# Rescheduling the feed-forward weight preparation and first-chunk gating across Pool, Scalar, Vector and Tensor engines

A Trainium2 kernel in raw Bass, reviewed for correctness before it was run.

## The reference

~~~python
import numpy as np
import jax
import jax.numpy as jnp
def _softmax(x, axis=-1):
    return jax.nn.softmax(x, axis=axis)
def _gelu(x):
    return jax.nn.gelu(x, approximate=True)
def _silu(x):
    return jax.nn.silu(x)
def _sigmoid(x):
    return jax.nn.sigmoid(x)
def _layernorm(x, axis=-1, eps=1e-05):
    m = jnp.mean(x, axis=axis, keepdims=True)
    v = jnp.var(x, axis=axis, keepdims=True)
    return (x - m) / jnp.sqrt(v + eps)
def _scatter_add(tgt, idx, src, axis=0):
    return tgt.at[idx].add(src)
def _segment_sum(src, seg, n):
    return jax.ops.segment_sum(src, seg, n)
kernel_name = 'mk_adaln_d1_jaxref_r8_d33931'
def setup_inputs(seed: int=0):
    np.random.seed(seed)
    _w = jnp.asarray
    def _L0_attn_setup():
        import jax, jax.numpy as jnp
        import numpy as np
        B, S, HID = (1, 512, 256)
        NH, NKV, D = (16, 4, 128)
        QPG = NH // NKV
        GROUP = (QPG + 2) * D
        TOTAL = NKV * GROUP
        key = jax.random.key(seed)
        k0, k1, k2 = jax.random.split(key, 3)
        x = jax.random.normal(k0, (B, S, HID), dtype=jnp.float32)
        weight_qkv = jax.random.normal(k1, (TOTAL, HID), dtype=jnp.float32) * 0.02
        weight_proj = jax.random.normal(k2, (HID, NH * D), dtype=jnp.float32) * 0.02
        return {'x': x, 'weight_qkv': weight_qkv, 'weight_proj': weight_proj}
    _L0_attn_in = _L0_attn_setup()
    def _L0_ffn_setup():
        import jax, jax.numpy as jnp
        import numpy as np
        HIDDEN = 256
        INTER = 1024
        SCALE = 64.0
        def fwht(x):
            orig_shape = x.shape
            n = orig_shape[-1]
            x = x.reshape(-1, n)
            h = 1
            while h < n:
                x = x.reshape(-1, n // (2 * h), 2, h)
                a, b = (x[:, :, 0, :], x[:, :, 1, :])
                x = jnp.stack([a + b, a - b], axis=2).reshape(-1, n)
                h *= 2
            return (x / jnp.sqrt(jnp.asarray(n, x.dtype))).reshape(orig_shape)
        key = jax.random.key(seed)
        ks = jax.random.split(key, 8)
        inp = jax.random.normal(ks[0], (4, 256, HIDDEN), dtype=jnp.float32)
        SU_ug = jnp.where(jax.random.bernoulli(ks[1], 0.5, (HIDDEN,)), 1.0, -1.0).astype(jnp.float32)
        SU_dp = jnp.where(jax.random.bernoulli(ks[2], 0.5, (INTER,)), 1.0, -1.0).astype(jnp.float32)
        Wscale_ug = jax.random.uniform(ks[3], (2 * INTER,), jnp.float32, 0.5, 1.5)
        Wscale_dp = jax.random.uniform(ks[4], (HIDDEN,), jnp.float32, 0.5, 1.5)
        W_up = jax.random.normal(ks[5], (INTER, HIDDEN), dtype=jnp.float32) * 0.02
        W_gate = jax.random.normal(ks[6], (INTER, HIDDEN), dtype=jnp.float32) * 0.02
        W_down = jax.random.normal(ks[7], (HIDDEN, INTER), dtype=jnp.float32) * 0.02
        return {'input': inp, 'SU_ug': SU_ug, 'SU_dp': SU_dp, 'Wscale_ug': Wscale_ug, 'Wscale_dp': Wscale_dp, 'W_up': W_up, 'W_gate': W_gate, 'W_down': W_down}
    _L0_ffn_in = _L0_ffn_setup()
    _L0_c = _w((lambda *s: np.random.randn(*s).astype(np.float32) * 0.05)(2, 256))
    _L0_wmod = _w((lambda *s: np.random.randn(*s).astype(np.float32) * 0.05)(256, 6 * 256) * 256 ** (-0.5))
    _d = {'L0_attn_x': _L0_attn_in['x'], 'L0_attn_weight_qkv': _L0_attn_in['weight_qkv'], 'L0_attn_weight_proj': _L0_attn_in['weight_proj'], 'L0_ffn_SU_ug': _L0_ffn_in['SU_ug'], 'L0_ffn_SU_dp': _L0_ffn_in['SU_dp'], 'L0_ffn_Wscale_ug': _L0_ffn_in['Wscale_ug'], 'L0_ffn_Wscale_dp': _L0_ffn_in['Wscale_dp'], 'L0_ffn_W_up': _L0_ffn_in['W_up'], 'L0_ffn_W_gate': _L0_ffn_in['W_gate'], 'L0_ffn_W_down': _L0_ffn_in['W_down'], 'L0_c': _L0_c, 'L0_wmod': _L0_wmod}
    _x0 = _d['L0_attn_x']
    _d['L0_attn_x'] = jax.random.normal(jax.random.fold_in(jax.random.key(seed), 1), (2, 1024, 256), dtype=_x0.dtype)
    del _x0
    return _d
def reference(L0_attn_x, L0_attn_weight_qkv, L0_attn_weight_proj, L0_ffn_SU_ug, L0_ffn_SU_dp, L0_ffn_Wscale_ug, L0_ffn_Wscale_dp, L0_ffn_W_up, L0_ffn_W_gate, L0_ffn_W_down, L0_c, L0_wmod):
    def _L0_attn_ref(x, weight_qkv, weight_proj):
        import jax, jax.numpy as jnp
        import numpy as np
        B, S, HID = (1, 512, 256)
        NH, NKV, D = (16, 4, 128)
        QPG = NH // NKV
        GROUP = (QPG + 2) * D
        TOTAL = NKV * GROUP
        b, s, _ = x.shape
        qkv = jnp.einsum('bsh,ph->bsp', x, weight_qkv).reshape(b, s, NKV, GROUP)
        q = qkv[..., :QPG * D].reshape(b, s, NKV, QPG, D)
        k = qkv[..., QPG * D:(QPG + 1) * D]
        v = qkv[..., (QPG + 1) * D:]
        scale = 1.0 / jnp.sqrt(jnp.float32(D))
        scores = jnp.einsum('bsgqd,btgd->bgqst', q, k) * scale
        causal = jnp.tril(jnp.ones((s, s), dtype=bool))
        scores = jnp.where(causal, scores, jnp.finfo(scores.dtype).min)
        attn = jax.nn.softmax(scores, axis=-1)
        out = jnp.einsum('bgqst,btgd->bsgqd', attn, v)
        out = out.reshape(b, s, NH * D)
        return jnp.einsum('bse,he->bsh', out, weight_proj)
    def _L0_ffn_ref(input, SU_ug, SU_dp, Wscale_ug, Wscale_dp, W_up, W_gate, W_down):
        import jax, jax.numpy as jnp
        import numpy as np
        HIDDEN = 256
        INTER = 1024
        SCALE = 64.0
        def fwht(x):
            orig_shape = x.shape
            n = orig_shape[-1]
            x = x.reshape(-1, n)
            h = 1
            while h < n:
                x = x.reshape(-1, n // (2 * h), 2, h)
                a, b = (x[:, :, 0, :], x[:, :, 1, :])
                x = jnp.stack([a + b, a - b], axis=2).reshape(-1, n)
                h *= 2
            return (x / jnp.sqrt(jnp.asarray(n, x.dtype))).reshape(orig_shape)
        n = SU_ug.shape[0]
        x = input.reshape(-1, n)
        x = fwht(x * SU_ug) / SCALE
        x_up = x @ W_up.T * (Wscale_ug[:INTER] * SCALE)
        x_gate = x @ W_gate.T * (Wscale_ug[INTER:] * SCALE)
        x = jax.nn.silu(x_gate) * x_up
        x = fwht(x * SU_dp) / SCALE
        x = x @ W_down.T * (Wscale_dp * SCALE)
        return x.reshape(input.shape)
    x = L0_attn_x
    mod = (_silu(L0_c) @ L0_wmod).reshape(L0_c.shape[0], 6, 1, -1)
    sa, ca, ga, sb, cb, gb = (mod[:, 0], mod[:, 1], mod[:, 2], mod[:, 3], mod[:, 4], mod[:, 5])
    ga = (2 * (ga >= 0) - 1) * jnp.maximum(jnp.abs(ga), 0.25)
    gb = (2 * (gb >= 0) - 1) * jnp.maximum(jnp.abs(gb), 0.25)
    h = _layernorm(x, axis=-1) * (1 + ca) + sa
    x = x + ga * _L0_attn_ref(h, L0_attn_weight_qkv, L0_attn_weight_proj)
    h = _layernorm(x, axis=-1) * (1 + cb) + sb
    x = x + gb * _L0_ffn_ref(h, L0_ffn_SU_ug, L0_ffn_SU_dp, L0_ffn_Wscale_ug, L0_ffn_Wscale_dp, L0_ffn_W_up, L0_ffn_W_gate, L0_ffn_W_down)
    return x
_drawn_inputs = setup_inputs
def setup_inputs(seed=0):
    import zlib
    import numpy as np
    out = dict(_drawn_inputs(seed))
    spreads = {}
    factors = {}
    for name, (base, spread) in spreads.items():
        noise = np.random.default_rng([zlib.crc32(name.encode()), seed]).standard_normal(out[name].shape)
        drawn = base * np.exp(spread * noise) if base else spread * noise
        out[name] = jnp.asarray(drawn.astype(out[name].dtype))
    for name, factor in factors.items():
        out[name] = (out[name] * factor).astype(out[name].dtype)
    return out
~~~

## The kernel before

This version passed the check below.

Parts that the change does not touch are left out, as marked.

~~~python
import numpy as np
import concourse.bass as bass
from concourse import mybir
from contextlib import ExitStack
F32 = mybir.dt.float32
F32R = mybir.dt.float32r
ALU = mybir.AluOpType
ACT = mybir.ActivationFunctionType
AX = mybir.AxisListType
P = 128
B, SEQ, HID = 2, 1024, 256
NKV, QPG, D = 4, 4, 128
INTER = 1024
KH = HID // P
NT = SEQ // P
NM = INTER // P
CH = 512
CT = CH // P
NC_B = SEQ // CH
LP = 2
QB = 32
NQ = P // QB
WIDE = SEQ + P
WHOLE = 1
NP = NT // LP
GW = (QPG + 1) * D
GV = 2 * D
NV = NT // 2
SCALE = float(D) ** -0.5
EPS = 1e-5
MASKED = -1e30
TURNS = B * NKV
NW = NT // 2
WINDOWS = [(NT - 1 - p, p) for p in range(NW)]
HEAD = 3
UNITS = []
for big, small in WINDOWS:
    UNITS += [(big, j) for j in range(HEAD)] + [(small, j) for j in range(small + 1)] + [(big, j) for j in range(HEAD, big + 1)]
NU = len(UNITS)
LAST = {i: max(n for n, u in enumerate(UNITS) if u[0] == i) for i in range(NT)}
SCORED = [i for pair in WINDOWS for i in pair]
FINISHED = [i for big, small in WINDOWS for i in (small, big)]
SA, CA, GA, SB, CB, GB = range(6)
QS = [[("q", h, half) for h in range(QPG)] for half in range(2)]
VS = [("v", 0, n) for n in range(NV)]
CHUNKS_FIRST = [("k", 0, 0)] + QS[0] + [("k", 0, 1)] + QS[1] + VS
CHUNKS_EVEN = [("k", 0, 0), ("k", 0, 1)] + QS[1] + VS + QS[0]
CHUNKS_ODD = [("k", 0, 0), ("k", 0, 1)] + QS[1] + QS[0]
LAG = 2
# ... lines 50 to 55 left out
CHUNKS_AT = [(4, 4, 3, 3), (3, 3, 2, 2)]
# ... lines 57 to 115 left out
                out += scores(t + 1, 0)[1:3]
            value()
        assert [i for _, i in due] == list(WINDOWS[-1][::-1])
    for n, i in enumerate(WINDOWS[-1][::-1]):
        out += [(TURNS - 1, "Y", i, 0), (TURNS - 1, "P", n, 0)]
    return out
WALK = walk()
TURNED = [(t, what, k) for t, what, n, _ in WALK for k in {"T": (n,), "L": (0,)}.get(what, ())]
PIECES = [0, 1, 4, 5, 2, 3]
FIRST = [("G", 0), ("P", 2), ("G", 1), ("D", 0), ("P", 3), ("G", 2), ("D", 1), ("P", 4), ("G", 3),
         ("D", 2), ("P", 5), ("G", 4), ("D", 3), ("L", 0), ("G", 5), ("D", 4), ("L", 1), ("G", 6), ("D", 5), ("L", 2),
         ("G", 7), ("L", 3), ("D", 6)]
def halves(i, h):
    n = i * P + (h + 1) * QB if i != WHOLE else (i + 1) * P
    return (2, n // 2) if n > CH else (1, n)
def build(nc, x_in, wqkv, wv, wproj, wmod, c_cols, wug, wdn, su_ug, su_dp, ws_ug, ws_dp, ident_in, mask_in, had_in, out):
    ctx = ExitStack()
    with ctx:
        def sb(name, shape, dt=F32):
            return ctx.enter_context(nc.sbuf_tensor(name, shape, dt))
        def sem(name):
            return ctx.enter_context(nc.semaphore(name))
# ... lines 138 to 216 left out
        psum = [ctx.enter_context(nc.psum_tensor(f"ps{n}", [P, 2 * CH], F32)) for n in range(4)]
        S = [psum[0], psum[1]]
        T = [psum[2][:, 0:CH], psum[2][:, CH:2 * CH]]
        X = [psum[3][:, 0:CH], psum[3][:, CH:2 * CH]]
        O = [X[(window(i) + (i < CT)) % 2] for i in range(NT)]
# ... lines 222 to 239 left out
        LN_SLOTS = [2, 1, 1]
# ... lines 241 to 257 left out
        PER_PE = {qkv_done: 12, s_done: 32, t_done: NU, pv_done: NU, y_done: NT}
        PER_ACT = {qkv_hi: 10, first_s: 1 + QPG, v_raw_s: 2, v_hi_s: 2, exp_done: 32, pth_done: NU, oh_done: NT}
        PER_DVE = {qkv_lo: 10, v_lo_s: 2, max_done: 32, ptl_done: NU, ol_done: NT, add_done: NT}
        PER_POOL = {prob_done: 32, rinv_done: 32}
# ... lines 262 to 314 left out
            if r == 1:
                return b * NKV + g, b * -NT + g * LP + NT, b * -1 + 1, b
            n = g * LN_SLOTS[r] + slot
            return n, r // 2 * NT + n * LP, r // 2, r // 2
        def sum_slot(piece):
            return piece - 4 if piece > 3 else 2 + piece % 2
        def halves_of(piece):
            return raw_sum[sum_slot(piece)], raw[piece][:, 1, :]
        W = [[S[1][:, 0:CH], S[1][:, CH:2 * CH]] if n == 1 else T for n in range(len(PIECES))]
        def g_slot(m):
            return 2 if m == NM - 1 else m % 2
        def ln_bank(r, b, g, slot):
            if r == 1:
                return ring(b * NKV + g, "L")
            return T[g % 2] if r == 2 else T[slot]
        block = ctx.enter_context(nc.Block())
        @block.sync
        def _(sp):
            for a in range(KH):
                sp.sem_inc(out_s[a], 16)
# ... lines 335 to 351 left out
            for t in range(TURNS):
# ... lines 353 to 362 left out
                if t % 2 and t + 1 < TURNS:
                    sp.wait_ge(wv_ready, (t + 1) // 2)
                    sp.dma_start(wv_raw[:, :, :], wv[(t + 1) // 2 % 2, :, :].rearrange("p (k n) -> p k n", k=KH)).then_inc(wvraw_s, 16)
            sp.wait_ge(v_lo_s, this(v_lo_s, TURNS - 1, 2))
            sp.dma_start(raw_down[:, :], wdn).then_inc(raw_s[4], 16)
            sp.dma_start(raw[0], wug[0, :, :].rearrange("p (k n) -> p k n", k=KH)).then_inc(raw_s[0], 16)
            sp.wait_ge(t_done, this(t_done, TURNS - 1, LAST[WINDOWS[2][0]] + 1))
            sp.dma_start(had_f, had_in.rearrange("p (a n) -> p a n", a=2)).then_inc(had_s, 16)
            for n in range(1, 4):
                done = [m for m, (i, j) in enumerate(UNITS) if window(i) % 2 == n // 2]
                sp.wait_ge(t_done, this(t_done, TURNS - 1, done[-1] + 1))
                sp.dma_start(raw[n], wug[n, :, :].rearrange("p (k n) -> p k n", k=KH)).then_inc(raw_s[n], 16)
            with sp.Fori(0, B * NC_B) as c:
# ... lines 376 to 382 left out
        def _(pool):
# ... lines 384 to 387 left out
            g_.memset(mone[:, :], -1.0)
            g_.memset(mhalf[:, :], -0.5).then_inc(pool_self, 1)
            def ln_rstd(r, b, g, slot):
                n = ln_step(r, b, g, slot)[0]
                pool.wait_ge(ln[r]["vare"], n + 1)
                g_.tensor_tensor(rstd[:, slot, :], vare[:, slot, :], mhalf[:, :], ALU.pow).then_inc(ln[r]["rstd"], 1)
            def ln_low(r, b, g, slot):
                n, block, _, _ = ln_step(r, b, g, slot)
                pool.wait_ge(ln[r]["hi"], n + LN_SLOTS[r] + 1)
                at = bass.ds(block * P, LP * P)
                g_.tensor_tensor(h_lo[:, :, at], h32[slot][:, :, :], h_hi[:, :, at].bitcast(F32), ALU.subtract).then_inc(ln[r]["lo"], 1)
            def split_w():
                g_.tensor_scalar(w_hi[:, :, :], w_raw[:, :, :], 1.0, 1.0, ALU.mult, ALU.mult).then_inc(w_hi_s, 1)
            def split_wv(t):
                pool.wait_ge(wvraw_s, (t // 2 + 1) * 16)
                if t:
                    pool.wait_ge(qkv_done, multiplied(t - 1, len(chunks(t - 1))))
                g_.tensor_scalar(wv_hi, wv_raw[:, :, :], 1.0, 1.0, ALU.mult, ALU.mult).then_inc(wv_hi_s, 1)
                pool.wait_ge(wv_hi_s, t // 2 + 1)
                g_.tensor_tensor(wv_lo, wv_raw[:, :, :], wv_hi.bitcast(F32), ALU.subtract).then_inc(wv_ready, 1)
            for r, slots in enumerate(LN_SLOTS):
                if r:
                    pool.sem_inc(ln[r]["lo"], slots)
            pool.wait_ge(pool_self, 1)
            for slot in range(2):
                ln_rstd(0, 0, 0, slot)
            for slot in range(2):
                ln_rstd(0, 0, 1, slot)
            def butterfly(stage):
                w = raw_dn
                if stage == 0:
                    pool.wait_ge(raw_s[4], 16)
                    g_.tensor_tensor(sum_dn, w[:, :, :, 0, :], w[:, :, :, 1, :], ALU.add)
                    g_.tensor_tensor(dif_dn, w[:, :, :, 0, :], w[:, :, :, 1, :], ALU.subtract).then_inc(fly_s, 1)
                else:
                    pool.wait_ge(fly_s, 1)
                    for one, z in enumerate((sum_dn, dif_dn)):
                        g_.tensor_tensor(w[:, 0, :, one, :], z[:, 0, :, :], z[:, 1, :, :], ALU.add)
                        last = g_.tensor_tensor(w[:, 1, :, one, :], z[:, 0, :, :], z[:, 1, :, :], ALU.subtract)
                    last.then_inc(fly_s, 1)
            def last_butterfly(n):
                a, b = raw[n][:, 0, :], raw[n][:, 1, :]
                pool.wait_ge(fly_s, 2)
                if n < 4:
                    pool.wait_ge(raw_s[n], 16)
                g_.tensor_tensor(raw_sum[sum_slot(n)], a, b, ALU.add)
                g_.tensor_tensor(b, a, b, ALU.subtract).then_inc(last_fly_s, 1)
            def split_piece(n):
                last_butterfly(PIECES[n])
                if n == 1:
                    pool.wait_ge(s_done, this(s_done, TURNS - 1, 32))
                if n < 4:
                    pool.wait_ge(last_fly_s, n + 1)
                    for k, z in enumerate(halves_of(PIECES[n])):
                        last = g_.tensor_scalar(raw_hi[n][:, k, :], z, 1.0, 1.0, ALU.mult, ALU.mult)
                    last.then_inc(rhi_s, 1)
                pool.wait_ge(rhi_s, n + 1)
                for k, z in enumerate(halves_of(PIECES[n])):
                    last = g_.tensor_tensor(raw_lo[n][:, k, :], z, raw_hi[n][:, k, :].bitcast(F32), ALU.subtract)
                last.then_inc(rlo_s, 1)
            def scale_wp(t):
                pool.wait_ge(gate_ok, 1)
                pool.wait_ge(wpraw_s, (t + 1) * 16)
                g_.tensor_tensor(wp_raw[:, :, :], wp_raw[:, :, :],
                                 ga_row[:, t // NKV:t // NKV + 1, :].to_broadcast([P, QPG, HID]), ALU.mult).then_inc(wp_scaled, 1)
            def split_wp(t):
                pool.wait_ge(y_done, this(y_done, t, 0))
                pool.wait_ge(wp_scaled, t + 1)
                pool.sem_inc(pool_gate, 1)
                g_.tensor_scalar(wp_hi[:, :, :], wp_raw[:, :, :], 1.0, 1.0, ALU.mult, ALU.mult).then_inc(wp_hi_s, 1)
                pool.wait_ge(wp_hi_s, t + 1)
                g_.tensor_tensor(wp_lo[:, :, :], wp_raw[:, :, :], wp_hi[:, :, :].bitcast(F32), ALU.subtract).then_inc(wp_ready, 1)
            def normalise(t, i, h):
                e = scored(i, h)
                at = place(i)
                pool.wait_ge(exp_done, this(exp_done, t, e))
                g_.tensor_tensor(rinv[:, at, h:h + 1], rsum[:, at, h:h + 1], mone[:, :], ALU.pow).then_inc(rinv_done, 1)
                pool.wait_ge(rinv_done, this(rinv_done, t, e))
                pool.sem_inc(pool_gate, 1)
                if i != WHOLE and i < CT and h < NQ - 1:
                    g_.memset(prob[:, window(i) % 2, h, i * P + (h + 1) * QB:(i + 1) * P], 0.0)
                g_.tensor_scalar(row(i, h), row(i, h), rinv[:, at, h:h + 1], 1.0, ALU.mult, ALU.mult).then_inc(prob_done, 1)
            for t, what, n, h in WALK:
                if what == "G":
                    pool.wait_ge(mods_read, 1)
                    for h in range(NQ - 1):
                        last = g_.memset(prob[:, :, h, WIDE - P + (h + 1) * QB:WIDE], 0.0)
# ... lines 475 to 481 left out
                if what == "W":
                    pool.wait_ge(wraw_s, (t + 2) * 16)
                    pool.wait_ge(qkv_done, multiplied(t, len(chunks(t))))
                    split_w()
                    pool.wait_ge(w_hi_s, t + 1)
                    g_.tensor_tensor(w_lo[:, :, :], w_raw[:, :, :], w_hi[:, :, :].bitcast(F32),
                                     ALU.subtract).then_inc(w_ready, 1)
                    if t % 2:
                        split_wv(t + 1)
                if what == "M":
                    split_wv(0)
                if what == "B" and n < 2:
                    butterfly(n)
                if what == "B" and n == 2:
                    split_piece(0)
                if what == "WM":
                    scale_wp(t)
                if what == "WP":
                    split_wp(t)
            for n in range(1, len(PIECES)):
                split_piece(n)
            ln_rstd(2, 0, 0, 0)
            for n in range(NP):
                if n + 1 < NP:
                    ln_rstd(2, 0, n + 1, 0)
                ln_low(2, 0, n, 0)
        @block.scalar
        def _(act):
            a_ = nc.scalar
            for s, n in PER_ACT.items():
                act.sem_inc(s, n)
            for r, slots in enumerate(LN_SLOTS):
                act.sem_inc(ln[r]["h32"], slots)
                act.sem_inc(ln[r]["hi"], slots)
            act.dma_start(ident[:, :], ident_in).then_inc(ident_s, 16)
            act.wait_ge(c_s, 16)
            a_.activation(sc[:, 1, :, :], sc[:, 0, :, :], ACT.Exp, scale=-1.0).then_inc(silu_e, 1)
            act.dma_start(su_u[:, :], su_ug).then_inc(small_s, 16)
            act.dma_start(su_d[:, :], su_dp).then_inc(small_s, 16)
            act.dma_start(ws_u[:, :], ws_ug).then_inc(small_s, 16)
            act.dma_start(ws_row[:, :], ws_dp).then_inc(small_s, 16)
            def ln_modulate(r, b, g, slot):
                n, block, batch, which = ln_step(r, b, g, slot)
                shift, gain = SA + 3 * which, CA + 3 * which
                act.wait_ge(ln[r]["lo"], n + 1)
                act.wait_ge(ln[r]["tr"], n + LN_SLOTS[r] + 1)
                for k in range(KH):
                    last = a_.activation(h32[slot][:, k, :], ln_bank(r, b, g, slot)[:, k * LP * P:(k + 1) * LP * P], ACT.Identity,
                                         scale=cols[:, bass.ds(gain, 1), k, bass.ds(batch, 1)].rearrange("p a b -> p (a b)"),
                                         bias=cols[:, bass.ds(shift, 1), k, bass.ds(batch, 1)].rearrange("p a b -> p (a b)"))
                last.then_inc(ln[r]["h32"], 1)
            act.wait_ge(wraw_s, 16)
            a_.activation(w_hi[:, :, :], w_raw[:, :, :], ACT.Copy).then_inc(w_first_s, 1)
            act.wait_ge(mod_ok, 1)
            for slot in range(2):
                ln_modulate(0, 0, 0, slot)
            def v_high(t):
                act.wait_ge(v_raw_s, this(v_raw_s, t // 2 * 2, NV))
                act.wait_ge(pv_done, this(pv_done, t, 0))
                for n in range(2):
                    a_.activation(v_hi[:, 4 * n:4 * n + 4, :], v_raw[:, t % 2, 4 * n:4 * n + 4, :], ACT.Copy).then_inc(v_hi_s, 1)
            def chunk(t, c):
                what, h, half = chunks(t)[c]
                act.wait_ge(qkv_done, multiplied(t, c + 1))
                span = slice(half * CH, (half + 1) * CH)
                if what == "v":
                    if half == 0:
                        act.wait_ge(v_lo_s, this(v_lo_s, t, 0))
                    a_.activation(v_raw[:, :, 2 * half:2 * half + 2, :],
                                  bank(t, c).rearrange("p (j g d) -> p g j d", j=2, g=2), ACT.Copy).then_inc(v_raw_s, 1)
                elif what == "k":
                    if half == 0:
                        a_.activation(k_first[:, :], bank(t, c)[:, 0:P], ACT.Copy).then_inc(first_s, 1)
                    a_.activation(k_hi[:, span], bank(t, c), ACT.Copy).then_inc(qkv_hi, 1)
                else:
                    if half == 0:
                        a_.activation(q_first[:, :, h, :], by_squares(bank(t, c)[:, 0:P]), ACT.Copy, scale=SCALE).then_inc(first_s, 1)
                    a_.activation(query_chunk(q_hi, h, half), by_squares(bank(t, c)), ACT.Copy, scale=SCALE).then_inc(qkv_hi, 1)
            def weights_high(n):
                piece = PIECES[n]
                for k in range(KH):
                    act.wait_ge(fmm_s, n * KH + k + 1)
                    if piece < 4:
                        a_.activation(wu_hi[:, k, piece * CH:(piece + 1) * CH], W[n][k], ACT.Identity,
                                      scale=su_u[:, k:k + 1]).then_inc(fhi_s, 1)
                    else:
                        for one in range(2):
                            m = 2 * (piece - 4) + one
                            last = a_.activation(wd_hi[k][:, m, :], W[n][k][:, one * HID:(one + 1) * HID],
                                                 ACT.Identity, scale=su_d[:, 4 * k + m:4 * k + m + 1])
                        last.then_inc(fhi_s, 1)
            def raw_high(n):
                act.wait_ge(last_fly_s, n + 1)
                if n == 4:
                    act.wait_ge(fmm_s, KH)
                for k, z in enumerate(halves_of(PIECES[n])):
                    last = a_.activation(raw_hi[n][:, k, :], z, ACT.Copy)
                last.then_inc(rhi_s, 1)
            waiting = []
            def exps():
                while waiting:
                    t, i, h = waiting.pop(0)
                    nb, w = halves(i, h)
                    act.wait_ge(max_done, this(max_done, t, scored(i, h)))
                    a_.activation(row(i, h).rearrange("p (a n) -> p a n", a=nb),
                                  score_banks(i, h).rearrange("p (a n) -> p a n", a=nb)[:, :, 0:w],
                                  ACT.Exp, bias=nmax[:, place(i), h:h + 1], scale=-1.0,
                                  accum_out=rsum[:, place(i), h:h + 1]).then_inc(exp_done, 1)
            for t, what, n, h in WALK:
# ... lines 591 to 602 left out
                    exps()
                    ln_modulate(1, t // NKV, t % NKV, 0)
                if what == "S":
                    exps()
                    waiting.append((t, n, h))
                if what == "T":
                    act.wait_ge(t_done, this(t_done, t, n + 1))
                    a_.activation(pt_hi[:, n % 3, :], ring(t, "T", n), ACT.Copy).then_inc(pth_done, 1)
                    exps()
                if what == "P":
                    weights_high(n)
                if what == "V" and n == LAST[UNITS[n][0]]:
                    i = UNITS[n][0]
                    act.wait_ge(pv_done, this(pv_done, t, n + 1))
                    a_.activation(by_head(o_hi[:, out_slot(i), :]), head_order(O[i]), ACT.Copy).then_inc(oh_done, 1)
            act.wait_ge(small_s, 5 * 16)
            a_.activation(sc[:, 1, :, :], sc[:, 0, :, :], ACT.Silu)
            def gate(c, m):
                act.wait_ge(g32_s, c * NM + m + 1)
                act.wait_ge(gu_s, c * NM + m + 1)
                a_.activation(silu[:, m % 2, :], S[m % 2][:, 0:CH], ACT.Silu,
                              scale=ws_u[:, NM + m:NM + m + 1]).then_inc(silu_s, 1)
            def gated_high(m):
                act.wait_ge(g32_s, m + 3)
                a_.activation(g_hi[:, g_slot(m), :], g32[:, m % 2, :], ACT.Copy).then_inc(ghi_s, 1)
            for what, n in FIRST:
                if what == "P":
                    weights_high(n)
                if what == "P" and n in (2, 3):
                    raw_high(n + 2)
                if what == "G":
                    gate(0, n)
                    gated_high(n)
                if what == "L":
                    ln_modulate(2, 0, n, 0)
            with act.Fori(1, B * NC_B) as c:
                for m in range(NM):
                    gate(c, m)
        @block.vector
        def _(dve):
            v_ = nc.vector
            for s, n in PER_DVE.items():
# ... lines 645 to 689 left out
            def ln_low(r, b, g, slot):
                n, block, _, _ = ln_step(r, b, g, slot)
                dve.wait_ge(ln[r]["hi"], n + LN_SLOTS[r] + 1)
                at = slice(block * P, (block + LP) * P)
                v_.tensor_tensor(h_lo[:, :, at], h32[slot][:, :, :], h_hi[:, :, at].bitcast(F32), ALU.subtract).then_inc(ln[r]["lo"], 1)
            for slot in range(2):
                dve.wait_ge(x_first_s[slot], 16)
# ... lines 697 to 703 left out
            for slot in range(2):
                ln_high(0, 0, 0, slot)
                ln_low(0, 0, 0, slot)
                if slot == 0:
                    at = slice(QPG * D, (QPG + 1) * D)
                    v_.tensor_tensor(w_lo[:, :, at], w_raw[:, :, at], w_hi[:, :, at].bitcast(F32), ALU.subtract).then_inc(w_key_s, 1)
            at = slice(0, QPG * D)
            v_.tensor_tensor(w_lo[:, :, at], w_raw[:, :, at], w_hi[:, :, at].bitcast(F32), ALU.subtract).then_inc(w_ready, 1)
            dve.wait_ge(x_in_s[1], 16)
            for slot in range(2):
# ... lines 714 to 739 left out
            def chunk(t, c):
# ... lines 741 to 745 left out
                else:
                    v_.scalar_tensor_tensor(query_chunk(q_lo, h, half), by_squares(bank(t, c)), SCALE,
                                            query_chunk(q_hi, h, half).bitcast(F32), ALU.mult, ALU.subtract).then_inc(qkv_lo, 1)
            def v_low(t):
                for n in range(2):
                    dve.wait_ge(v_hi_s, this(v_hi_s, t, n + 1))
                    v_.tensor_tensor(v_lo[:, 4 * n:4 * n + 4, :], v_raw[:, t % 2, 4 * n:4 * n + 4, :],
                                     v_hi[:, 4 * n:4 * n + 4, :].bitcast(F32), ALU.subtract).then_inc(v_lo_s, 1)
            def weights_low(n):
                piece = PIECES[n]
                for k in range(KH):
                    dve.wait_ge(fhi_s, n * KH + k + 1)
                    if piece < 4:
                        at = slice(piece * CH, (piece + 1) * CH)
                        v_.scalar_tensor_tensor(wu_lo[:, k, at], W[n][k], su_u[:, k:k + 1], wu_hi[:, k, at].bitcast(F32),
                                                ALU.mult, ALU.subtract).then_inc(wf_ok, 1)
                    else:
                        for one in range(2):
# ... lines 764 to 768 left out
            for t, what, n, h in WALK:
                if what == "C" and chunks(t)[n][0] != "v":
                    chunk(t, n)
                if what == "P":
                    weights_low(n)
                if what == "M":
                    modulations()
                if what == "LH0":
                    for slot in range(2):
                        ln_high(0, 0, 1, slot)
                        ln_low(0, 0, 1, slot)
                if what == "H":
                    dve.wait_ge(had_s, 16)
                    for a in range(2):
                        last = v_.tensor_copy(had_r[a], had_f[:, a, :])
                    last.then_inc(consts, 1)
                if what == "G":
                    gates()
                if what == "GB":
                    gate_down(n)
                if what == "VS":
                    v_low(t)
                if what == "LF":
                    dve.wait_ge(x_in_s[2], (B - 1) * NC_B * 16)
                    dve.wait_ge(add_done, this(add_done, t, 0))
# ... lines 794 to 798 left out
                if what == "S":
                    nb, w = halves(n, h)
                    dve.wait_ge(s_done, this(s_done, t, scored(n, h)))
                    scores = score_banks(n, h).rearrange("p (a n) -> p a n", a=nb)[:, :, 0:w]
                    stop = SEQ if n != WHOLE else SEQ + P - (h + 1) * QB
# ... lines 804 to 806 left out
                if what == "T":
                    dve.wait_ge(pth_done, this(pth_done, t, n + 1))
                    v_.tensor_tensor(pt_lo[:, n % 3, :], ring(t, "T", n), pt_hi[:, n % 3, :].bitcast(F32),
                                     ALU.subtract).then_inc(ptl_done, 1)
                if what == "V" and n == LAST[UNITS[n][0]]:
                    i = UNITS[n][0]
                    dve.wait_ge(oh_done, this(oh_done, t, FINISHED.index(i) + 1))
                    v_.tensor_tensor(by_head(o_lo[:, out_slot(i), :]), head_order(O[i]), by_head(o_hi[:, out_slot(i), :].bitcast(F32)),
                                     ALU.subtract).then_inc(ol_done, 1)
                if what == "Y":
                    dve.wait_ge(y_done, this(y_done, t, FINISHED.index(n) + 1))
                    tile = x[:, t // NKV * NT + n, :]
                    v_.tensor_tensor(tile, O[n][:, 0:HID], tile, ALU.add).then_inc(add_done, 1)
            def gated(c, m, split=True):
                dve.wait_ge(silu_s, c * NM + m + 1)
                v_.scalar_tensor_tensor(g32[:, m % 2, :], S[m % 2][:, CH:2 * CH], ws_u[:, m:m + 1], silu[:, m % 2, :],
                                        ALU.mult, ALU.mult).then_inc(g32_s, 1)
                dve.wait_ge(g32_s, c * NM + m + 3)
                if split:
                    v_.tensor_copy(g_hi[:, g_slot(m), :], g32[:, m % 2, :]).then_inc(ghi_s, 1)
                dve.wait_ge(ghi_s, c * NM + m + 1)
                v_.tensor_tensor(g_lo[:, g_slot(m), :], g32[:, m % 2, :], g_hi[:, g_slot(m), :].bitcast(F32),
                                 ALU.subtract).then_inc(g_ok, 1)
            def scale_out(c):
                for a in range(KH):
                    dve.wait_ge(dn_s, c * KH + a + 1)
                    v_.tensor_tensor(scaled[:, 2 * a:2 * a + 2, :], X[a].rearrange("p (j n) -> p j n", j=2),
                                     gb_row[:, bass.ds(c // NC_B, 1), :].to_broadcast([P, 2, HID]), ALU.mult).then_inc(scaled_s, 1)
            def finish(c):
                for a in range(KH):
                    dve.wait_ge(scaled_s, (c + 1) * KH + a + 1)
                    dve.wait_ge(out_s[a], (c + 1) * 16)
                    v_.tensor_tensor(o_out[:, 2 * a:2 * a + 2, :], scaled[:, 2 * a:2 * a + 2, :],
                                     x[:, bass.ds(c * CT + 2 * a, 2), :], ALU.add).then_inc(fin_s, 1)
            for what, n in FIRST:
                if what == "P":
                    weights_low(n)
                    if n == 4:
                        ln_front(2, 0, 0, 0)
                        ln_normalise(2, 0, 0, 0)
                        ln_front(2, 0, 1, 0)
                if what == "G":
                    gated(0, n, False)
                if what == "L":
                    if n + 1 < NP:
                        ln_normalise(2, 0, n + 1, 0)
                    ln_high(2, 0, n, 0)
                    if n + 2 < NP:
                        ln_front(2, 0, n + 2, 0)
            with dve.Fori(1, B * NC_B) as c:
                gated(c, 0)
                scale_out(c - 1)
                gated(c, 1)
                finish(c - 1)
                for m in range(2, NM):
                    gated(c, m)
            scale_out(B * NC_B - 1)
            finish(B * NC_B - 1)
        @block.tensor
        def _(pe):
            mm, tr = nc.tensor.matmul, nc.tensor.transpose
            for s, n in PER_PE.items():
                pe.sem_inc(s, n)
            def three(dst, w_h, w_l, r_h, r_l, start, stop):
                mm(dst, w_h, r_h, start=start, stop=False)
                mm(dst, w_h, r_l, start=False, stop=False)
# ... lines 873 to 912 left out
            def chunk(t, c):
# ... lines 914 to 926 left out
                elif c >= 4:
                    pe.wait_ge(*evicted(t, c - (2 if t == 0 and c > 9 else 4)))
                if what == "v":
                    if half == 0:
# ... lines 931 to 944 left out
            def weights(n):
# ... lines 946 to 948 left out
                if n == 1:
                    pe.wait_ge(exp_done, this(exp_done, TURNS - 1, 32))
                pe.wait_ge(rlo_s, n + 1)
                if n > 1:
                    pe.wait_ge(wf_ok, KH * n)
                mat = had_r[PIECES[n] // 4]
                for k in range(KH):
                    mm(W[n][k], mat, raw_hi[n][:, k, :], start=True, stop=False)
                    mm(W[n][k], mat, raw_lo[n][:, k, :], start=False, stop=True).then_inc(fmm_s, 1)
            for t, what, n, h in WALK:
                if what == "C":
# ... lines 960 to 968 left out
                if what == "S":
# ... lines 970 to 981 left out
                    if n == 0:
                        pe.wait_ge(first_s, this(first_s, t, 1 + QPG))
                        mm(dst[:, 0:w], q_first[:, h, :, :].rearrange("p h q -> p (h q)"), k_first[:, 0:w],
                           start=True, stop=True).then_inc(s_done, 1)
                        continue
                    for a in range(nb):
# ... lines 988 to 992 left out
                    for a in range(nb):
                        last = mm(dst[:, a * CH:a * CH + wide], queries(q_lo, n, h), k_hi[:, a * w:a * w + wide],
                                  start=False, stop=True)
                    last.then_inc(s_done, 1)
                if what == "T":
                    i, j = UNITS[n]
# ... lines 999 to 1006 left out
                if what == "V":
                    i, j = UNITS[n]
                    p = window(i)
                    if j == 0 and t == p == 0:
                        pe.wait_ge(*evicted(t, len(chunks(t)) - (2 if i >= CT else 1)))
                    elif j == 0 and i >= CT:
                        pe.wait_ge(add_done, this(add_done, t, 2 * p - 1))
                    elif j == 0:
                        pe.wait_ge(add_done, this(add_done, t, 2 * p))
                    if n == 0:
                        pe.wait_ge(v_lo_s, this(v_lo_s, t, 1))
                    if i == NT - 1 and j == CT:
                        pe.wait_ge(v_lo_s, this(v_lo_s, t, 2))
                    pe.wait_ge(pth_done, this(pth_done, t, n + 1))
                    mm(O[i], v_hi[:, j, :], pt_hi[:, n % 3, :], start=j == 0, stop=False)
                    mm(O[i], v_lo[:, j, :], pt_hi[:, n % 3, :], start=False, stop=False)
                    pe.wait_ge(ptl_done, this(ptl_done, t, n + 1))
                    mm(O[i], v_hi[:, j, :], pt_lo[:, n % 3, :], start=False, stop=j == i).then_inc(pv_done, 1)
                if what == "P":
                    weights(n)
                if what == "Y":
                    f = FINISHED.index(n) + 1
                    if f == 1:
                        pe.wait_ge(wp_ready, t + 2)
                    pe.wait_ge(ol_done, this(ol_done, t, f))
                    for q in range(QPG):
                        at = slice(q * P, (q + 1) * P)
# ... lines 1034 to 1036 left out
            def gate_up(c, m):
                pe.wait_ge(g32_s, c * NM + m + 1)
                at = m // 2 * CH + m % 2 * P
                for a in (0, 1):
                    for k in range(KH):
                        col = at + (0 if a else 2 * P)
                        last = three(S[m % 2][:, a * CH:(a + 1) * CH], wu_hi[:, k, col:col + P], wu_lo[:, k, col:col + P],
                                     h_hi[:, k, bass.ds(c * CH, CH)], h_lo[:, k, bass.ds(c * CH, CH)],
                                     k == 0, k == KH - 1)
                last.then_inc(gu_s, 1)
            def down(c, m):
                if m == 0:
                    pe.wait_ge(scaled_s, (c + 1) * KH)
                pe.wait_ge(g_ok, c * NM + m + 1)
                for tile in range(CT):
                    at = slice(tile * P, (tile + 1) * P)
                    last = three(X[tile // 2][:, tile % 2 * HID:(tile % 2 + 1) * HID],
                                 g_hi[:, g_slot(m), at], g_lo[:, g_slot(m), at],
                                 wd_hi[m // 4][:, m % 4, :], wd_lo[m // 4][:, m % 4, :], m == 0 and tile % 2 == 0, m == NM - 1 and tile % 2 == 1)
                    if m == NM - 1 and tile % 2:
                        last.then_inc(dn_s, 1)
            for what, n in FIRST:
                if what == "P":
                    weights(n)
                if what == "G":
                    if n == 0:
                        pe.wait_ge(ln[1]["lo"], TURNS + LN_SLOTS[1])
                    if n == 1:
                        pe.wait_ge(wf_ok, KH * 2)
                    if n % 2 == 0:
                        pe.wait_ge(wf_ok, KH * (PIECES.index(n // 2) + 1))
                    gate_up(0, n)
                if what == "D":
                    if n in (0, 2):
                        pe.wait_ge(wf_ok, KH * (PIECES.index(4 + n // 2) + 1))
                    down(0, n)
                if what == "L":
                    if n == 0:
                        pe.wait_ge(wf_ok, KH * len(PIECES))
                    ln_transpose(2, 0, n, 0)
            with pe.Fori(1, B * NC_B) as c:
                gate_up(c, 0)
                down(c - 1, NM - 1)
                for m in range(1, NM):
                    gate_up(c, m)
# ... lines 1082 to 1087 left out
def kernel(**inputs):
# ... lines 1089 to 1118 left out
    for name, a in arrays.items():
        a = np.ascontiguousarray(a)
        feed[f"in_{name}"] = a
        args.append(nc.dram_tensor(f"in_{name}", a.shape, mybir.dt.from_np(a.dtype), kind="ExternalInput").ap())
    args.append(nc.dram_tensor("out_y", (B * NT, P, HID), F32, kind="ExternalOutput").ap())
# ... lines 1124 to 1127 left out
~~~

## The change

The change shortens the passage from attention into the feed-forward block. Rounding the weight pieces at index 1, 2 and 3 to float32r moves from Pool to the Scalar engine, so Pool runs its last butterflies ahead and, after the first piece, does only the low parts. The Hadamard copy moves from Vector to Scalar.

In the first chunk the gate product is split from its high/low rounding by new "R" steps, and `g_hi` and `g_lo` rotate over three slots so the down projection may lag further. Most attention-value products now take one wait on `ptl_done` and a plain `three` call.

~~~diff
--- before.py
+++ after.py
@@ -121,11 +121,11 @@
     return out
 WALK = walk()
 TURNED = [(t, what, k) for t, what, n, _ in WALK for k in {"T": (n,), "L": (0,)}.get(what, ())]
 PIECES = [0, 1, 4, 5, 2, 3]
-FIRST = [("G", 0), ("P", 2), ("G", 1), ("D", 0), ("P", 3), ("G", 2), ("D", 1), ("P", 4), ("G", 3),
-         ("D", 2), ("P", 5), ("G", 4), ("D", 3), ("L", 0), ("G", 5), ("D", 4), ("L", 1), ("G", 6), ("D", 5), ("L", 2),
-         ("G", 7), ("L", 3), ("D", 6)]
+FIRST = [("G", 0), ("P", 2), ("R", 0), ("G", 1), ("P", 3), ("R", 1), ("G", 2), ("R", 2), ("D", 0), ("P", 4), ("G", 3), ("R", 3),
+         ("D", 1), ("P", 5), ("D", 2), ("G", 4), ("R", 4), ("D", 3), ("L", 0), ("G", 5), ("R", 5), ("D", 4), ("L", 1),
+         ("G", 6), ("R", 6), ("D", 5), ("L", 2), ("G", 7), ("R", 7), ("L", 3), ("D", 6)]
 def halves(i, h):
     n = i * P + (h + 1) * QB if i != WHOLE else (i + 1) * P
     return (2, n // 2) if n > CH else (1, n)
 def build(nc, x_in, wqkv, wv, wproj, wmod, c_cols, wug, wdn, su_ug, su_dp, ws_ug, ws_dp, ident_in, mask_in, had_in, out):
@@ -320,10 +320,10 @@
             return piece - 4 if piece > 3 else 2 + piece % 2
         def halves_of(piece):
             return raw_sum[sum_slot(piece)], raw[piece][:, 1, :]
         W = [[S[1][:, 0:CH], S[1][:, CH:2 * CH]] if n == 1 else T for n in range(len(PIECES))]
-        def g_slot(m):
-            return 2 if m == NM - 1 else m % 2
+        def g_slot(m, first=False):
+            return 2 if m == NM - 1 else m % 3 if first else m % 2
         def ln_bank(r, b, g, slot):
             if r == 1:
                 return ring(b * NKV + g, "L")
             return T[g % 2] if r == 2 else T[slot]
@@ -431,17 +431,14 @@
                 if n < 4:
                     pool.wait_ge(raw_s[n], 16)
                 g_.tensor_tensor(raw_sum[sum_slot(n)], a, b, ALU.add)
                 g_.tensor_tensor(b, a, b, ALU.subtract).then_inc(last_fly_s, 1)
-            def split_piece(n):
-                last_butterfly(PIECES[n])
-                if n == 1:
-                    pool.wait_ge(s_done, this(s_done, TURNS - 1, 32))
-                if n < 4:
-                    pool.wait_ge(last_fly_s, n + 1)
-                    for k, z in enumerate(halves_of(PIECES[n])):
-                        last = g_.tensor_scalar(raw_hi[n][:, k, :], z, 1.0, 1.0, ALU.mult, ALU.mult)
-                    last.then_inc(rhi_s, 1)
+            def first_high():
+                pool.wait_ge(last_fly_s, 1)
+                for k, z in enumerate(halves_of(PIECES[0])):
+                    last = g_.tensor_scalar(raw_hi[0][:, k, :], z, 1.0, 1.0, ALU.mult, ALU.mult)
+                last.then_inc(rhi_s, 1)
+            def raw_low_part(n):
                 pool.wait_ge(rhi_s, n + 1)
                 for k, z in enumerate(halves_of(PIECES[n])):
                     last = g_.tensor_tensor(raw_lo[n][:, k, :], z, raw_hi[n][:, k, :].bitcast(F32), ALU.subtract)
                 last.then_inc(rlo_s, 1)
@@ -492,15 +489,25 @@
                     split_wv(0)
                 if what == "B" and n < 2:
                     butterfly(n)
                 if what == "B" and n == 2:
-                    split_piece(0)
+                    last_butterfly(PIECES[0])
+                    first_high()
                 if what == "WM":
                     scale_wp(t)
                 if what == "WP":
                     split_wp(t)
-            for n in range(1, len(PIECES)):
-                split_piece(n)
+            raw_low_part(0)
+            last_butterfly(PIECES[1])
+            last_butterfly(PIECES[2])
+            last_butterfly(PIECES[3])
+            raw_low_part(1)
+            raw_low_part(2)
+            last_butterfly(PIECES[4])
+            raw_low_part(3)
+            last_butterfly(PIECES[5])
+            raw_low_part(4)
+            raw_low_part(5)
             ln_rstd(2, 0, 0, 0)
             for n in range(NP):
                 if n + 1 < NP:
                     ln_rstd(2, 0, n + 1, 0)
@@ -571,8 +578,10 @@
                                                  ACT.Identity, scale=su_d[:, 4 * k + m:4 * k + m + 1])
                         last.then_inc(fhi_s, 1)
             def raw_high(n):
                 act.wait_ge(last_fly_s, n + 1)
+                if n == 1:
+                    act.wait_ge(s_done, this(s_done, TURNS - 1, 32))
                 if n == 4:
                     act.wait_ge(fmm_s, KH)
                 for k, z in enumerate(halves_of(PIECES[n])):
                     last = a_.activation(raw_hi[n][:, k, :], z, ACT.Copy)
@@ -608,14 +617,25 @@
                 if what == "T":
                     act.wait_ge(t_done, this(t_done, t, n + 1))
                     a_.activation(pt_hi[:, n % 3, :], ring(t, "T", n), ACT.Copy).then_inc(pth_done, 1)
                     exps()
+                    if t == TURNS - 1 and n == NU - 1:
+                        raw_high(1)
+                if what == "H":
+                    act.wait_ge(had_s, 16)
+                    for a in range(2):
+                        last = a_.activation(had_r[a], had_f[:, a, :], ACT.Copy)
+                    last.then_inc(consts, 1)
                 if what == "P":
                     weights_high(n)
+                    if n == 0:
+                        raw_high(3)
                 if what == "V" and n == LAST[UNITS[n][0]]:
                     i = UNITS[n][0]
                     act.wait_ge(pv_done, this(pv_done, t, n + 1))
                     a_.activation(by_head(o_hi[:, out_slot(i), :]), head_order(O[i]), ACT.Copy).then_inc(oh_done, 1)
+                    if t == TURNS - 1 and n == NU - 1:
+                        raw_high(2)
             act.wait_ge(small_s, 5 * 16)
             a_.activation(sc[:, 1, :, :], sc[:, 0, :, :], ACT.Silu)
             def gate(c, m):
                 act.wait_ge(g32_s, c * NM + m + 1)
@@ -623,16 +643,19 @@
                 a_.activation(silu[:, m % 2, :], S[m % 2][:, 0:CH], ACT.Silu,
                               scale=ws_u[:, NM + m:NM + m + 1]).then_inc(silu_s, 1)
             def gated_high(m):
                 act.wait_ge(g32_s, m + 3)
-                a_.activation(g_hi[:, g_slot(m), :], g32[:, m % 2, :], ACT.Copy).then_inc(ghi_s, 1)
+                a_.activation(g_hi[:, g_slot(m, True), :], g32[:, m % 2, :], ACT.Copy).then_inc(ghi_s, 1)
             for what, n in FIRST:
                 if what == "P":
                     weights_high(n)
-                if what == "P" and n in (2, 3):
-                    raw_high(n + 2)
+                if what == "P" and n == 3:
+                    raw_high(5)
                 if what == "G":
                     gate(0, n)
+                    if n == 0:
+                        raw_high(4)
+                if what == "R":
                     gated_high(n)
                 if what == "L":
                     ln_modulate(2, 0, n, 0)
             with act.Fori(1, B * NC_B) as c:
@@ -776,13 +799,8 @@
                 if what == "LH0":
                     for slot in range(2):
                         ln_high(0, 0, 1, slot)
                         ln_low(0, 0, 1, slot)
-                if what == "H":
-                    dve.wait_ge(had_s, 16)
-                    for a in range(2):
-                        last = v_.tensor_copy(had_r[a], had_f[:, a, :])
-                    last.then_inc(consts, 1)
                 if what == "G":
                     gates()
                 if what == "GB":
                     gate_down(n)
@@ -816,18 +834,23 @@
                 if what == "Y":
                     dve.wait_ge(y_done, this(y_done, t, FINISHED.index(n) + 1))
                     tile = x[:, t // NKV * NT + n, :]
                     v_.tensor_tensor(tile, O[n][:, 0:HID], tile, ALU.add).then_inc(add_done, 1)
-            def gated(c, m, split=True):
+            def gated(c, m):
                 dve.wait_ge(silu_s, c * NM + m + 1)
                 v_.scalar_tensor_tensor(g32[:, m % 2, :], S[m % 2][:, CH:2 * CH], ws_u[:, m:m + 1], silu[:, m % 2, :],
                                         ALU.mult, ALU.mult).then_inc(g32_s, 1)
+            def gated_high(c, m):
                 dve.wait_ge(g32_s, c * NM + m + 3)
-                if split:
-                    v_.tensor_copy(g_hi[:, g_slot(m), :], g32[:, m % 2, :]).then_inc(ghi_s, 1)
+                v_.tensor_copy(g_hi[:, g_slot(m), :], g32[:, m % 2, :]).then_inc(ghi_s, 1)
+            def gated_low(c, m, first=False):
                 dve.wait_ge(ghi_s, c * NM + m + 1)
-                v_.tensor_tensor(g_lo[:, g_slot(m), :], g32[:, m % 2, :], g_hi[:, g_slot(m), :].bitcast(F32),
+                v_.tensor_tensor(g_lo[:, g_slot(m, first), :], g32[:, m % 2, :], g_hi[:, g_slot(m, first), :].bitcast(F32),
                                  ALU.subtract).then_inc(g_ok, 1)
+            def product(c, m):
+                gated(c, m)
+                gated_high(c, m)
+                gated_low(c, m)
             def scale_out(c):
                 for a in range(KH):
                     dve.wait_ge(dn_s, c * KH + a + 1)
                     v_.tensor_tensor(scaled[:, 2 * a:2 * a + 2, :], X[a].rearrange("p (j n) -> p j n", j=2),
@@ -845,22 +868,24 @@
                         ln_front(2, 0, 0, 0)
                         ln_normalise(2, 0, 0, 0)
                         ln_front(2, 0, 1, 0)
                 if what == "G":
-                    gated(0, n, False)
+                    gated(0, n)
+                if what == "R":
+                    gated_low(0, n, True)
                 if what == "L":
                     if n + 1 < NP:
                         ln_normalise(2, 0, n + 1, 0)
                     ln_high(2, 0, n, 0)
                     if n + 2 < NP:
                         ln_front(2, 0, n + 2, 0)
             with dve.Fori(1, B * NC_B) as c:
-                gated(c, 0)
+                product(c, 0)
                 scale_out(c - 1)
-                gated(c, 1)
+                product(c, 1)
                 finish(c - 1)
                 for m in range(2, NM):
-                    gated(c, m)
+                    product(c, m)
             scale_out(B * NC_B - 1)
             finish(B * NC_B - 1)
         @block.tensor
         def _(pe):
@@ -1016,13 +1041,18 @@
                     if n == 0:
                         pe.wait_ge(v_lo_s, this(v_lo_s, t, 1))
                     if i == NT - 1 and j == CT:
                         pe.wait_ge(v_lo_s, this(v_lo_s, t, 2))
-                    pe.wait_ge(pth_done, this(pth_done, t, n + 1))
-                    mm(O[i], v_hi[:, j, :], pt_hi[:, n % 3, :], start=j == 0, stop=False)
-                    mm(O[i], v_lo[:, j, :], pt_hi[:, n % 3, :], start=False, stop=False)
-                    pe.wait_ge(ptl_done, this(ptl_done, t, n + 1))
-                    mm(O[i], v_hi[:, j, :], pt_lo[:, n % 3, :], start=False, stop=j == i).then_inc(pv_done, 1)
+                    if n >= NU - 2:
+                        pe.wait_ge(pth_done, this(pth_done, t, n + 1))
+                        mm(O[i], v_hi[:, j, :], pt_hi[:, n % 3, :], start=j == 0, stop=False)
+                        mm(O[i], v_lo[:, j, :], pt_hi[:, n % 3, :], start=False, stop=False)
+                        pe.wait_ge(ptl_done, this(ptl_done, t, n + 1))
+                        mm(O[i], v_hi[:, j, :], pt_lo[:, n % 3, :], start=False, stop=j == i).then_inc(pv_done, 1)
+                    else:
+                        pe.wait_ge(ptl_done, this(ptl_done, t, n + 1))
+                        three(O[i], v_hi[:, j, :], v_lo[:, j, :], pt_hi[:, n % 3, :], pt_lo[:, n % 3, :],
+                              j == 0, j == i).then_inc(pv_done, 1)
                 if what == "P":
                     weights(n)
                 if what == "Y":
                     f = FINISHED.index(n) + 1
@@ -1043,16 +1073,16 @@
                         last = three(S[m % 2][:, a * CH:(a + 1) * CH], wu_hi[:, k, col:col + P], wu_lo[:, k, col:col + P],
                                      h_hi[:, k, bass.ds(c * CH, CH)], h_lo[:, k, bass.ds(c * CH, CH)],
                                      k == 0, k == KH - 1)
                 last.then_inc(gu_s, 1)
-            def down(c, m):
+            def down(c, m, first=False):
                 if m == 0:
                     pe.wait_ge(scaled_s, (c + 1) * KH)
                 pe.wait_ge(g_ok, c * NM + m + 1)
                 for tile in range(CT):
                     at = slice(tile * P, (tile + 1) * P)
                     last = three(X[tile // 2][:, tile % 2 * HID:(tile % 2 + 1) * HID],
-                                 g_hi[:, g_slot(m), at], g_lo[:, g_slot(m), at],
+                                 g_hi[:, g_slot(m, first), at], g_lo[:, g_slot(m, first), at],
                                  wd_hi[m // 4][:, m % 4, :], wd_lo[m // 4][:, m % 4, :], m == 0 and tile % 2 == 0, m == NM - 1 and tile % 2 == 1)
                     if m == NM - 1 and tile % 2:
                         last.then_inc(dn_s, 1)
             for what, n in FIRST:
@@ -1068,9 +1098,9 @@
                     gate_up(0, n)
                 if what == "D":
                     if n in (0, 2):
                         pe.wait_ge(wf_ok, KH * (PIECES.index(4 + n // 2) + 1))
-                    down(0, n)
+                    down(0, n, True)
                 if what == "L":
                     if n == 0:
                         pe.wait_ge(wf_ok, KH * len(PIECES))
                     ln_transpose(2, 0, n, 0)
~~~

## The check

The check is the build for the chip, then a run in the instruction-level simulator with its race detector on. The run must end, and the outputs must be finite and agree with the reference within bounds. The ways it can end:

A. it passes
B. a data race: two accesses to the same memory (SBUF, PSUM or DRAM) that nothing orders, a PSUM bank conflict among them
C. a semaphore race: a wait that different increments can meet, or an increment or clear that is not ordered with a wait and can change what the wait sees
D. deadlock or hang: instructions wait on each other for ever, whether the build finds the cycle, the simulator stops, or the run times out
E. NaN or inf turns up in an output or on the way
F. wrong values: finite, but they differ from the reference by more than the check allows
G. a read of memory that was never written or still holds another tile's data, or an access out of bounds
H. the build refuses the kernel: no space, an operand or instruction that the hardware rules do not allow, or a check of the builder such as low-precision accumulation
I. the chip stops the program with an error

## The review, before the run

**g_hi / g_lo slots, first chunk.** `m % 3 if first`, with 7 in slot 2, gives slots 0,1,2,0,1,2,0,2 for m=0..7. A write for m follows `gu_s` of m, so the last reader must precede G(m) on PE.
- PE order is G0 P2 G1 P3 G2 D0 P4 G3 D1 P5 D2 G4 D3 L0 G5 D4 L1 G6 D5 L2 G7 L3 D6.
- G3 follows D0, G4 follows D1, G5 follows D2, G6 follows D3, and G7 follows D5.
- In the loop, slot 0 needs D6 and slot 1 needs D4; both are earlier. PE finishes matmuls in program order (the Trainium skill, "TensorE: Matmul & The Clock Gate").
- `first` is passed in ACT `gated_high`, DVE `gated_low(0, n, True)` and PE `down(0, n, True)`, so the three agree.

**g32, silu, S.** On DVE, R(m) always precedes G(m+2), and `gated_low` waits on `ghi_s`, so ACT's read of `g32` ends before the slot is rewritten. That wait also covers the dropped `g32_s` wait, because ACT waits `g32_s >= m+3` before incrementing. FIRST holds eight R steps, so `ghi_s` is 8 when the loop asks for 9.

**rhi_s, now from two engines.** Pool adds the first increment and ACT the other five. ACT's first needs `last_fly_s >= 2`. Pool gives that only after `raw_low_part(0)` has waited for `rhi_s >= 1`. No wait can be met by the wrong increment.

**raw_sum reuse.** Pieces 0,1,4,5,2,3 use slots 2,3,0,1,2,3. The fifth butterfly rewrites slot 2 after `raw_low_part(0)`. The sixth rewrites slot 3 after `raw_low_part(1)`, which waited for ACT's read through `rhi_s >= 2`.

**Moved s_done wait.** `raw_high(1)` waits for all 32 scores and for Pool's walk through `last_fly_s`. ACT therefore knows what Pool knew before, and `raw_lo[1]` inherits it through `rhi_s`. The butterflies of pieces 4 and 5 now run before that wait. They are safe only if `raw_sum` slots 0 and 1 do not overlay the query/key storage. Slots 2 and 3 were already written without it, and every butterfly waits for `fly_s >= 2`, which suggests storage shared with the dead `sum_dn`/`dif_dn`.

**raw_hi[4].** It is written after G0 instead of after P2, so `fmm_s` is known to be 4 rather than 6. The explicit `fmm_s >= KH` names piece 0's buffer as the one reused. `raw_lo[4]` follows through `rhi_s >= 5`.

**Deadlock.**
- Pool tail: low0, fly1, fly2, fly3, low1, low2, fly4, low3, fly5, low4, low5.
- ACT: high1 at the last T, high2 at the last V, high3 at P0, high4 at G0, high5 at P3.
- Each `raw_high(n)` needs fly n, and every fly precedes the low that waits for it.
- PE P4 needs `rlo_s` 5, hence high4, which precedes P2 on ACT. PE P5 needs high5, which follows P3. D0 and D2 need `wf_ok` 6 and 8, from P2 and P3. G4 needs 10, from P4. No cycle.
- `raw_high(1)` needs Pool's walk finished. `exps()` runs just before it, so pending normalisations can proceed. A last-turn "L" after the final T would block this, but that placement is unlikely.

**Hadamard copy on ACT.** It waits for `had_s`, which follows the last turn's `t_done`. Its `consts` increment is therefore ordered after any early increment PE waited for. ACT Copy to float32r is already used for `pt_hi`.

**V step.** DVE increments `ptl_done` only after waiting for `pth_done`, so one wait covers both operands. `three` takes the arguments in this order and returns an instruction, as `gate_up` shows.

**PSUM.** T banks keep the `wf_ok` wait `KH * n`. S[1] is released before G1 by `wf_ok >= 4`. X is reached by D0 after `wf_ok >= 6`, past the last Y reads.

**Numerics.** The high/low split compensates the same way whichever engine rounds.

**Least trust.** The overlays in the omitted allocation lines: slot 2 of `g_hi`/`g_lo` is now written at R2, while pieces 2 and 3 are still being prepared, and `raw_sum` slots 0 and 1 are written earlier.

Chances: A 74, B 13, C 2, D 5, E 1, F 3, G 1, H 1, I 0.
Forecast: A

## The result

The version failed with a data race.

~~~text
RaceCondition: Single-core race (core 0)
WRITE(dif_down) without proper synchronization with prior op READ(dif_down) which is Pool instruction #679, but this WRITE is only synchronized with Pool instructions through #678.
Prior Instruction I-1704 :  PL TensorTensor wait:S[raw_hi_done]>=2 out=[dt.float32r@k_lo_set:[[1024, 128], [1, 512]]] in=[dt.float32@dif_down_set+512:[[1024, 128], [1, 512]], dt.float32@k_hi_set:[[1024, 128], [1, 512]]] op=AluOpType.subtract 
Current Instruction I-1718 :  PL TensorTensor wait:S[raw_loaded3]>=16 out=[dt.float32@dif_down_set+512:[[1024, 128], [1, 512]]] in=[dt.float32@prob_set+7424:[[9216, 128], [1, 512]], dt.float32@prob_set+8576:[[9216, 128], [1, 512]]] op=AluOpType.add 
~~~

## The repair

A later version passed the same check. Against the failing version:

~~~diff
--- before.py
+++ after.py
@@ -422,18 +422,20 @@
                 else:
                     pool.wait_ge(fly_s, 1)
                     for one, z in enumerate((sum_dn, dif_dn)):
                         g_.tensor_tensor(w[:, 0, :, one, :], z[:, 0, :, :], z[:, 1, :, :], ALU.add)
                         last = g_.tensor_tensor(w[:, 1, :, one, :], z[:, 0, :, :], z[:, 1, :, :], ALU.subtract)
                     last.then_inc(fly_s, 1)
             def last_butterfly(n):
                 a, b = raw[n][:, 0, :], raw[n][:, 1, :]
                 pool.wait_ge(fly_s, 2)
+                if PIECES.index(n) > 3:
+                    pool.wait_ge(rlo_s, PIECES.index(n) - 3)
                 if n < 4:
                     pool.wait_ge(raw_s[n], 16)
                 g_.tensor_tensor(raw_sum[sum_slot(n)], a, b, ALU.add)
                 g_.tensor_tensor(b, a, b, ALU.subtract).then_inc(last_fly_s, 1)
             def first_high():
                 pool.wait_ge(last_fly_s, 1)
                 for k, z in enumerate(halves_of(PIECES[0])):
                     last = g_.tensor_scalar(raw_hi[0][:, k, :], z, 1.0, 1.0, ALU.mult, ALU.mult)
                 last.then_inc(rhi_s, 1)
~~~

## Why

**The two instructions.** The prior instruction carries `wait:S[raw_hi_done]>=2` and subtracts `k_hi` from `dif_down_set+512`. That is the first subtract of `raw_low_part(1)`. With `k = 0` and `PIECES[1] = 1`, its operand `z` is `raw_sum[sum_slot(1)]`, and `sum_slot(1) = 2 + 1 % 2 = 3`.

The current instruction carries `wait:S[raw_loaded3]>=16` and writes the same region with an add. That is `g_.tensor_tensor(raw_sum[sum_slot(n)], a, b, ALU.add)` in `last_butterfly(PIECES[5])`. Here `PIECES[5] = 3`, and `sum_slot(3) = 2 + 3 % 2 = 3`.

So Pool reads `raw_sum` slot 3 and Pool later overwrites it. The program lists them in that order, but the checker wants a semaphore wait that shows the read has completed.

**What Pool knows of its own progress.** The new tail is low0, fly1, fly2, fly3, low1, low2, fly4, low3, fly5, low4, low5. No printed line makes Pool wait on `last_fly_s` after `first_high`, or on `rlo_s` at all. The waits for `fly_s >= 2` and `rhi_s >= 1` are met by Pool instructions from before this tail. Of the tail's own instructions Pool learns the completion only through ACT:
- Before fly5 the furthest such wait is `rhi_s >= 4` in `raw_low_part(3)`.
- The fourth `rhi_s` increment comes from ACT's `raw_high(3)`, which waited for `last_fly_s >= 4`.
- The fourth `last_fly_s` increment sits on the subtract of fly3, the Pool instruction directly before the first subtract of low1.

That is the tool's arithmetic. Pool is synchronised through #678, read as fly3's subtract, and the conflicting read is #679.

**Why the version before passed.** Its loop ran butterfly, high and low for one piece before the next. In `split_piece(2)` and `split_piece(3)` Pool itself waited with `pool.wait_ge(last_fly_s, n + 1)` for butterflies issued after low1, so low1 was known complete before slot 3 was reused. The change moved the rounding of those pieces to ACT and dropped that wait on Pool. It also hoisted fly2 and fly3 above low1, so the remaining chain ends one instruction short.

**The repair.** It adds this to `last_butterfly`:

`if PIECES.index(n) > 3:` / `pool.wait_ge(rlo_s, PIECES.index(n) - 3)`

For piece 3 the index is 5, so the wait is `rlo_s >= 2`. The second `rlo_s` increment sits on the last subtract of `raw_low_part(1)`, which follows the flagged read. The wait is a true completion order placed ahead of the write, so it cures the ordering rather than hiding the report. It cannot deadlock, because both increments belong to earlier Pool instructions whose own waits have already been met.

For piece 2 the index is 4, so the wait is `rlo_s >= 1`. That protects slot 2, read by low0. By the same arithmetic slot 2 was already covered: `rhi_s >= 3` in `raw_low_part(2)` rests on `last_fly_s >= 3`, the subtract of fly2, issued after low0. This half is therefore not needed for the reported race; a version without it was not run.

The repair leaves the rest of the change as it was: the three `g_hi` slots, the R steps, the Hadamard copy on ACT and the `three` call in the V step. They have nothing to do with this race, and the repaired version passed with them.

**Not settled.** The individual Pool instruction numbers are not printed beyond #678 and #679, so naming #678 rests on program order.

## On a chip

Harm on a chip looks unlikely, though nothing was run on one. The Trainium skill's page "GPSIMD Engine Reference" says each Q7 core serves its own 16 partitions and starts the next instruction once its share of the last is finished; this read and write cover the same partitions, with seven engine instructions of Pool between them in the code. That page's measured hazard is a read of partitions another core wrote, and it reports no measurement of a write after a read.

## The review in hindsight

The step that went wrong is: "The sixth rewrites slot 3 after `raw_low_part(1)`, which waited for ACT's read through `rhi_s >= 2`." It closed ACT's read of slot 3 but left Pool's own read to program order, assuming without a check that one engine's order is enough. The sentence before it, on slot 2, made the same assumption; that slot happened to be covered by semaphores.

The printed code argued against the assumption. Pool waits on its own increments in many places: `pool.wait_ge(pool_self, 1)`, `pool.wait_ge(fly_s, 1)`, `pool.wait_ge(wp_hi_s, t + 1)`. The diff itself deletes `pool.wait_ge(last_fly_s, n + 1)` from the per-piece path. The review had written out the new Pool order. Asking which Pool instruction `rhi_s >= 4` proves complete leads to `last_fly_s >= 4`, hence fly3, which that list puts just before low1.

The section on least trust pointed at hidden overlays and at `raw_sum` slots 0 and 1. The fault needed no hidden layout: `sum_slot(1)` and `sum_slot(3)` both give 3 in printed lines.

## What to carry to other kernels

When work moves from one engine to another, list the waits that go with it and ask which of them also told the first engine that its own earlier instructions were complete. For each buffer reused on a single engine, follow the semaphore chain back to the last instruction it proves done and compare that with the last reader; here it fell one instruction short. Hoisting producers above a consumer can move that proven point back to before the consumer even when every cross-engine wait still holds.
